# A change to a kernel

A Trainium2 kernel in raw Bass. Each change is traced through the code before it is run; then its result is given, and at the end why.

## The inputs

From the reference program:

~~~python
kernel_name = 'mk_gnn_resnorm_d2_gnn_r8_21c742'
_drawn_inputs = setup_inputs
def setup_inputs(seed: int=0):
    np.random.seed(seed)
    _w = jnp.asarray
    def _rec_inputs():
        import jax
        import jax.numpy as jnp
        _gk = jax.random.key(seed)
        x = -0.0003019 + 1 * jax.random.normal(jax.random.fold_in(_gk, 1), (2500, 1024), jnp.float32)
        src = jax.random.randint(jax.random.fold_in(_gk, 2), (80000,), 0, 2500, jnp.int32)
        dst = jnp.minimum((2500 * jax.random.uniform(jax.random.fold_in(_gk, 3), (80000,)) ** 2.0).astype(jnp.int32), 19999)
        _o = jnp.argsort(dst, stable=True)
        src = src[_o]
        dst = dst[_o]
        edge_weight = jax.random.uniform(jax.random.fold_in(_gk, 12), (80000,), jnp.float32, 0.0, 0.999998)
        return (x, src, dst, edge_weight)
    x, src, dst, edge_weight = _rec_inputs()
    def _L0_gnn_setup():
        import jax, jax.numpy as jnp
        import numpy as np
        N, IN_FEAT, OUT_FEAT, HEADS, E = (2500, 1024, 256, 4, 40000)
        NEG_SLOPE = 0.2
        key = jax.random.key(seed)
        k1, k2, k3, k4, k5, k6 = jax.random.split(key, 6)
        h = jax.random.normal(k1, (N, IN_FEAT), dtype=jnp.float32)
        src = jax.random.randint(k2, (E,), 0, N, dtype=jnp.int32)
        dst = jax.random.randint(k3, (E,), 0, N, dtype=jnp.int32)
        W = jax.random.normal(k4, (HEADS, IN_FEAT, OUT_FEAT), dtype=jnp.float32) * (1.0 / np.sqrt(IN_FEAT))
        a_l = jax.random.normal(k5, (HEADS, OUT_FEAT), dtype=jnp.float32) * (1.0 / np.sqrt(OUT_FEAT))
        a_r = jax.random.normal(k6, (HEADS, OUT_FEAT), dtype=jnp.float32) * (1.0 / np.sqrt(OUT_FEAT))
        return {'h': h, 'W': W, 'a_l': a_l, 'a_r': a_r, 'src': src, 'dst': dst}
    _L0_gnn_all = _L0_gnn_setup()
    _L0_gnn_in = {k: v for k, v in _L0_gnn_all.items() if k in ('W', 'a_l', 'a_r')}
    del _L0_gnn_all
    def _L1_gnn_setup():
        import jax, jax.numpy as jnp
        import numpy as np
        N_NODES = 2500
        N_EDGES = 40000
        F_IN = 1024
        F_OUT = 1024
        key = jax.random.key(seed)
        k1, k2, k3, k4, k5 = jax.random.split(key, 5)
        x = jax.random.normal(k1, (N_NODES, F_IN), dtype=jnp.float32)
        std = 1.0 / np.sqrt(F_OUT)
        W = jax.random.uniform(k2, (F_IN, F_OUT), minval=-std, maxval=std, dtype=jnp.float32)
        edge_w = jax.random.uniform(k3, (N_EDGES,), dtype=jnp.float32)
        src = jax.random.randint(k4, (N_EDGES,), 0, N_NODES, dtype=jnp.int32)
        dst = jax.random.randint(k5, (N_EDGES,), 0, N_NODES, dtype=jnp.int32)
        return {'x': x, 'W': W, 'edge_w': edge_w, 'src': src, 'dst': dst}
    _L1_gnn_all = _L1_gnn_setup()
    _L1_gnn_in = {k: v for k, v in _L1_gnn_all.items() if k in ('W',)}
    del _L1_gnn_all
    return {'x': x, 'src': src, 'dst': dst, 'edge_weight': edge_weight, 'L0_gnn_W': _L0_gnn_in['W'], 'L0_gnn_a_l': _L0_gnn_in['a_l'], 'L0_gnn_a_r': _L0_gnn_in['a_r'], 'L1_gnn_W': _L1_gnn_in['W']}
def setup_inputs(seed=0):
    import zlib
    import numpy as np
    out = dict(_drawn_inputs(seed))
    spreads = {}
    factors = {}
    for name, (base, spread) in spreads.items():
        noise = np.random.default_rng([zlib.crc32(name.encode()), seed]).standard_normal(out[name].shape)
        drawn = base * np.exp(spread * noise) if base else spread * noise
        out[name] = jnp.asarray(drawn.astype(out[name].dtype))
    for name, factor in factors.items():
        out[name] = (out[name] * factor).astype(out[name].dtype)
    return out
~~~

## The kernel

This version passes the check below. Parts that the changes do not touch are left out, as marked.

~~~python
import concourse.bass as bass
from concourse import mybir
from contextlib import ExitStack
def gat_gcn_resnorm(nc, x, src, dst, edge_weight, W0, a_l, a_r, W1, out):
    f32, f32r = mybir.dt.float32, mybir.dt.float32r
    bf16, f16, i32 = mybir.dt.bfloat16, mybir.dt.float16, mybir.dt.int32
    ALU, ACT, AX = mybir.AluOpType, mybir.ActivationFunctionType, mybir.AxisListType
    N, F = x.shape
    H, _, FH = W0.shape
    E = src.shape[0]
    T = 125
    NT = N // T
    KF = F // 128
    HALF = F // 2
    FA = FH + 1
    C = E // 128
    CB = C // T
    WD = 25
    WC = WD * NT
    WT = T // WD
    NW = N // WD
    SUBS = (13, 12)
    NS = len(SUBS)
    SUB0 = [sum(SUBS[:k]) for k in range(NS)]
    NB = 2 * NS * WT
    BATCH = 3
    PAIR = 2
    CPAD = C + 2 * PAIR - 1
    PARTS = 3
    R = PARTS * H
# ... lines 31 to 34 left out
    ROUNDS_MAX = NW * NS * C
    PER_TILE = WT * NS
# ... lines 37 to 45 left out
    x_t = x.rearrange("(t p) f -> t p f", p=T)
    out_t = out.rearrange("(t p) f -> t p f", p=T)
    def tile_of(dram, t):
        return dram[bass.ds(t, 1)].rearrange("o p f -> (o p) f")
    ctx = ExitStack()
    with ctx:
        def sem(name):
            return ctx.enter_context(nc.semaphore(name))
        SIZE = {f32: 4, f32r: 4, i32: 4, bf16: 2, f16: 2}
        BASE = (nc.sbuf_base + 31) // 32 * 32
        LIMIT = nc.sbuf_top - BASE
        class Region:
            def __init__(self, at):
                self.at = at
            def __call__(self, name, shape, dt=f32):
                n = SIZE[dt]
                for d in shape[1:]:
                    n *= d
                self.at = (self.at + 31) // 32 * 32
                t = nc.alloc_sbuf_tensor_at(name, shape, dt, offset=BASE + self.at)
                self.at += n
                assert self.at <= LIMIT, (name, self.at)
                return t
# ... lines 69 to 78 left out
        low = l0("low", [128, CPAD])
        weight = [l0(f"weight{j}", [128, CPAD]) for j in range(PARTS)]
        ranges = l0("ranges", [1, (NT + 1) * NB], i32)
        iota = l0("iota", [128, WC], f16)
        lane = l0("lane", [128, 1])
        rng = l0("rng", [128, 8])
        rng_i = l0("rng_i", [128, 2 * NS], i32)
        elr = l0("elr", [128, NT, 2 * H])
        part_f = l0("part_f", [128, NT, 2, H])
        elc = l0("elc", [128, NT, 2, 2 * R], bf16)
        lrow = l0("lrow", [128, NT, 2, T], bf16)
        block_mask = l0("block_mask", [128, H, T], bf16)
        z = l0("z", [T, NT, H, FA])
        after_z = l0.at
# ... lines 93 to 106 stand in the diff
        edge = prep("edge", [T, 9, CB, 128])
        w_raw = prep("w_raw", [128, KF, F])
        assert prep.at <= after_z
        prep1 = Region(after_z + 4 * KF * F)
        diag = prep1("diag", [T, 2 * CB, T])
# ... lines 112 to 114 left out
        agg = Region(after_z)
        count = agg("count", [T, 2, NT, T])
        wsum = agg("wsum", [T, NT, T])
        absent = agg("absent", [T, NT, WD])
        reach = agg("reach", [T, H, NT, WD])
        peak = agg("peak", [T, H, T])
        small = agg("small", [128, 12, H])
        q = agg("q", [T, 2, H])
        qc = agg("qc", [T, 2, 2 * R], bf16)
        qrow = agg("qrow", [128, 2, H, T], bf16)
        e_both = [agg(f"e_both{j}", [T, 2, H * T]) for j in range(2)]
        e_max = [agg(f"e_max{j}", [T, H * T]) for j in range(2)]
        prob = [agg(f"prob{j}", [T, H, T]) for j in range(4)]
        class Hots:
            def __init__(self, name, chunks):
                self.s = agg(f"{name}_s", [128, chunks, T], bf16)
                self.d = agg(f"{name}_d", [128, chunks, max(SUBS) * NT], bf16)
                self.w = [agg(f"{name}_w{j}", [128, chunks, T], bf16) for j in range(PARTS)]
        batch_hots = [Hots(f"batch{b}", BATCH) for b in range(2)]
        pair_hots = [Hots(f"pair{b}", PAIR) for b in range(2)]
# ... lines 135 to 142 stand in the diff
        w1_lo = l1p("w1_lo", [128, KF, HALF], f32r)
# ... lines 144 to 151 stand in the diff
        GS = NT // NG
        w2_hi = [l1a(f"w2_hi{g}", [T, GS, T], f32r) for g in range(NG)]
        w2_lo = [l1a(f"w2_lo{g}", [T, GS, T], f32r) for g in range(NG)]
        yres = [l1a(f"yres{b}", [T, F]) for b in range(2)]
        ysum = l1a("ysum", [T, F])
        ynew = l1a("ynew", [T, F])
        ps = ctx.enter_context(nc.psum_tensor("ps", [128, 8, 512], f32))
        COUNT, WSUM, SCORE = 4, 5, 6
        EL_BANKS = (0, 1, 2, 3, SCORE)
        assert 2 * NT == 8 * len(EL_BANKS)
        def bf_view(bank):
            return ps[:, bank, :].bitcast(bf16)
# ... lines 164 to 173 stand in the diff
        S = {n: sem(n) for n in names}
        block = ctx.enter_context(nc.Block())
        def load_bounds(eng, regs, tile):
            eng.load(regs, ranges[0:1, bass.ds(NB * tile, NB)])
        def first_of(eng, regs, n):
            return eng.snap(regs[2 * n], min_val=0, max_val=C - BATCH)
        def end_of(eng, regs, n):
            return eng.snap(regs[2 * n + 1], min_val=0, max_val=C)
        @block.sync
        def _(sp):
# ... lines 184 to 186 left out
            for b, arrived in enumerate((S["x0_in"], S["x1_in"])):
                sp.dma_start(xt[b][:, :], x_t[b]).then_inc(arrived, 16)
            for h in range(H):
                sp.dma_start(w_raw[:, :, h * FH:(h + 1) * FH],
# ... lines 191 to 206 stand in the diff
                sp.wait_ge(S["w2_out"], 16 * t + 16)
                sp.sem_inc(S["wsum_free"], 1)
            def rows_in_out(t):
                sp.wait_ge(S["xsum_made"], t + 1)
                sp.dma_start(tile_of(xraw_dram, t), xsum[:, :]).then_inc(S["xsum_out"], 16)
                sp.wait_ge(S["xsum_out"], 16 * t + 16)
                sp.sem_inc(S["xsum_free"], 1)
            def residual_in(t):
                sp.wait_ge(S["res_free"], t + 1)
                sp.dma_start(xres[:, :], tile_of(x_t, t)).then_inc(S["res_in"], 16)
            sp.sem_inc(S["wsum_free"], 1)
            sp.sem_inc(S["xsum_free"], 1)
            weights_out(0)
            with sp.Fori(0, NT - 1) as t:
                residual_in(t)
                weights_out(t + 1)
                rows_in_out(t)
# ... lines 224 to 238 stand in the diff
                        sp.dma_start(yt[b][:, :], tile_of(xraw_dram, 2 * i + b)).then_inc(arrived, 16)
            sp.wait_ge(S["sup_lo_made"], 2 * NT)
            sp.wait_ge(S["sup_hi_made"], 2 * NT)
            arrived1 = (S["w2_in0"], S["w2_in1"])
            def tile_in(t, b):
                sp.dma_start(w2_raw[b].rearrange("p s d -> p (s d)"), tile_of(w2_dram, t)).then_inc(arrived1[b], 16)
                sp.dma_start(yres[b][:, :], tile_of(xraw_dram, t)).then_inc(arrived1[b], 16)
            def tile_out(t):
                sp.wait_ge(S["l1_made"], t + 1)
                sp.dma_start(tile_of(out_t, t), ynew[:, :]).then_inc(S["l1_out"], 16)
                sp.wait_ge(S["l1_out"], 16 * t + 16)
                sp.sem_inc(S["l1_free"], 1)
            sp.sem_inc(S["l1_free"], 1)
# ... lines 252 to 262 left out
        def _(pool):
            n = [0]
            def link(ins):
                n[0] += 1
                ins.then_inc(S["const_self"], 1)
                pool.wait_ge(S["const_self"], n[0])
# ... lines 269 to 283 left out
            link(pool.memset(lrow[:], 0.0))
            pool.sem_inc(S["const_made"], 1)
            pool.wait_ge(S["z_kept"], NT)
            pool.wait_ge(S["z_kept_act"], NT)
# ... lines 288 to 294 stand in the diff
            batches = pool.alloc_register("pool_batches")
            pool.reg_mov(batches, 0)
            more = pool.alloc_register("pool_more")
            pairs = pool.alloc_register("pool_pairs")
            pool.reg_mov(pairs, 0)
            links = pool.alloc_register("pool_links")
            pool.reg_mov(links, 0)
            tops = pool.alloc_register("pool_tops")
            pool.reg_mov(tops, 0)
            def weigh(hots, c, chunks, done):
                pool.tensor_tensor(hots.w[2][:, :, :], hots.s[:, :, :],
# ... lines 306 to 312 stand in the diff
                pool.reg_add(more, regs[2 * n], BATCH)
# ... lines 314 to 323 stand in the diff
                                   elr[0:T, :, 0:H].rearrange("p s (h o) -> p h s o", o=1).to_broadcast([T, H, NT, WD]),
                                   ALU.add).then_inc(S["reach_made"], 1)
            def windows(a):
                for n in range(PER_TILE):
                    rest(n)
                    if n + 1 < PER_TILE:
                        batch(n + 1)
                    else:
                        load_bounds(pool, regs, a + 1)
                        batch(0)
                    if n >= NS and n % NS == 0:
                        reaches(a, n // NS - 1)
                reaches(a, WT - 1)
            def softmax_rows(a):
# ... lines 338 to 342 left out
                def link_a(ins):
# ... lines 344 to 347 left out
                    pool.wait_ge(S["chain_pool"], pool.snap(links, min_val=0, max_val=NT * POOL_LINKS) + n)
# ... lines 349 to 352 left out
                pool.wait_ge(S["top_made"], pool.snap(tops, min_val=0, max_val=NT) + 1)
# ... lines 354 to 368 left out
                pool.sem_inc(S["q_made"], 1)
# ... lines 370 to 381 left out
        def turn(pe, tiles, arrived, done, t, b, turned):
            pe.wait_ge(arrived[b], done)
            for k in range(KF):
                last = pe.transpose(ps[:, k // 4, (k % 4) * T:(k % 4 + 1) * T],
                                    tiles[b][:, k * 128:(k + 1) * 128], ident[0:T, 0:T])
            last.then_inc(turned, 1)
        @block.tensor
        def _(pe):
            pe.wait_ge(S["const_made"], 1)
            pe.wait_ge(S["edge_made"], 1)
            for a in range(2 + PARTS):
                if a == 4:
                    pe.wait_ge(S["edge_kept"], 1)
                for b in range(CB):
                    last = pe.transpose(ps[:, 2 * (a % 4) + b // 3, (b % 3) * T:(b % 3 + 1) * T], edge[:, 1 + a, b, :], ident[0:T, 0:T])
                last.then_inc(S["edge_turned"], 1)
            pe.wait_ge(S["diag_made"], 1)
            for a in range(2):
                for b in range(CB):
                    last = pe.matmul(ps[0:T, 2 + 2 * a + b // 3, (b % 3) * T:(b % 3 + 1) * T], ones[0:T, 0:T],
                                     diag[:, a * CB + b, :], start=True, stop=True)
            last.then_inc(S["range_spread"], 1)
# ... lines 404 to 406 left out
            def features(i, final):
                for b in range(2):
# ... lines 409 to 412 left out
                    for n in range(2):
                        pe.wait_ge(S["w_lo_made"], n + 1)
                        at = slice(n * HALF, (n + 1) * HALF)
                        for k in range(KF):
                            last = three_products(pe, ps[0:T, 2 + 2 * b + n, :], xT_hi[b][:, k, :], xT_lo[b][:, k, :],
                                                  w_hi[:, k, at], w_lo[:, k, at], k == 0, k == KF - 1)
                    last.then_inc(S["product"], 1)
# ... lines 420 to 426 left out
            pe.sem_inc(S["batch_used"], 2)
            pe.sem_inc(S["pair_used"], 2)
            pe.sem_inc(S["agg_done"], 4)
            regs = [pe.alloc_register(f"pe_bound{k}") for k in range(NB)]
            more = pe.alloc_register("pe_more")
            pairs = pe.alloc_register("pe_pairs")
            pe.reg_mov(pairs, 0)
            def count_chunks(hots, chunks, k, value, sems, first):
                made, w_act, w_pool, used = sems
                at = slice(SUB0[k] * NT, (SUB0[k] + SUBS[k]) * NT)
# ... lines 437 to 442 left out
                for c in range(chunks):
                    for j in range(PARTS):
                        last = pe.matmul(ps[0:T, WSUM, at], hots.w[j][:, c, :], hots.d[:, c, 0:SUBS[k] * NT],
                                         start=first and c == 0 and j == 0, stop=True, skip_group_check=True)
                last.then_inc(S[used], 1)
            def part_of_window(a, n):
                if n % NS == 0:
                    pe.wait_ge(S["bank_kept"], WT * a + n // NS + 1)
# ... lines 451 to 459 left out
            def turn_peaks(a):
                pe.wait_ge(S["peak_made"], a + 1)
                pe.wait_ge(S["bank_kept"], WT * a + WT + 1)
                for h in range(H):
                    last = pe.transpose(ps[0:T, COUNT, h * T:(h + 1) * T], peak[:, h, :], ident[0:T, 0:T])
                last.then_inc(S["peak_turned"], 1)
            def turn_logits(a):
                pe.wait_ge(S["q_made"], a + 1)
                for v in range(2):
                    last = pe.transpose(bf_view(WSUM)[0:2 * R, v * 128:v * 128 + T], qc[:, v, :], ident_b[0:T, 0:T])
                last.then_inc(S["q_turned"], 1)
            def scores(t, s):
                pe.wait_ge(S["exp_done"], NT * t + s + 1)
                for v in range(2):
                    last = pe.matmul(ps[0:T, SCORE + v, 0:H * T], lrow[:, s, v, :],
                                     qrow[:, v].rearrange("p h d -> p (h d)"), start=True, stop=True)
                last.then_inc(S["scores"], 1)
            def attend(t, s):
                pe.wait_ge(S["prob_done"], NT * t + s + 3)
                for h in range(H):
                    if s == 0:
                        pe.wait_ge(S["agg_kept"], H * t + h + 1)
                    last = pe.matmul(ps[0:T, h, 0:FA], prob[s % 4][:, h, :], z[:, s, h, :],
                                     start=(s == 0), stop=(s == NT - 1))
                last.then_inc(S["agg_done"], 1)
# ... lines 485 to 501 left out
            for n in range(PER_TILE):
                part_of_window(0, n)
                if n == 3:
                    pe.wait_ge(S["elc_made"], 1)
                    for m in range(2 * NT):
                        last = pe.transpose(bf_view(EL_BANKS[m // 8])[0:2 * R, (m % 8) * 128:(m % 8) * 128 + T],
                                            elc[0:T, m // 2, m % 2, :], ident_b[0:T, 0:T])
                    last.then_inc(S["el_turned"], 1)
# ... lines 510 to 515 left out
            with pe.Fori(0, NT - 1) as t:
                load_bounds(pe, regs, t + 1)
                tile(t, True)
            tile(NT - 1, False)
            pe.wait_ge(S["agg_kept"], H * NT + H)
# ... lines 521 to 527 stand in the diff
                    for b in range(2):
                        t = 2 * i + b
                        pe.wait_ge(S["yT_lo_made"], NT * n + t + 1)
                        if not (final and b):
                            pe.wait_ge(S["y_norm"], NT * n + t + 2)
                            turn(pe, yt, ys, 16 * (NT // 2) * n + 16 * i + 16 + 16 * b, t + 1, 1 - b, S["y_turned"])
                        for k in range(KF):
                            last = three_products(pe, ps[0:T, 2 + b, :], yT_hi[b][:, k, :], yT_lo[b][:, k, :],
                                                  w1_hi[:, k, :], w1_lo[:, k, :], k == 0, k == KF - 1)
                        last.then_inc(S["y_product"], 1)
                with pe.Fori(0, NT // 2 - 1) as i:
                    features1(i, False)
                features1(NT // 2 - 1, True)
            pe.wait_ge(S["sup_lo_made"], 2 * NT)
            pe.sem_inc(S["group_used"], NG)
            with pe.Fori(0, NT // 2) as i:
                for b in range(2):
                    t = 2 * i + b
                    pe.wait_ge(S["l1_agg_kept"], t + 1)
                    for g in range(NG):
# ... lines 548 to 556 stand in the diff
        def _(act):
            def turned_hi(turned, t, xT, made):
                act.wait_ge(turned, t)
                act.activation(xT.rearrange("p (a k) n -> p a (k n)", a=2), ps[:, 0:2, 0:KF // 2 * T], ACT.Copy).then_inc(made, 1)
            act.wait_ge(S["weights_in"], 16 * H)
            for n in range(2):
                at = slice(n * HALF, (n + 1) * HALF)
                act.activation(w_hi[:, :, at], w_raw[:, :, at], ACT.Copy).then_inc(S["w_hi_made"], 1)
            turned_hi(S["turned"], 1, xT_hi[0], S["xT_hi_made"])
            def features(i, final):
                for b in range(2):
                    t = 2 * i + b
                    if not (final and b):
                        turned_hi(S["turned"], t + 2, xT_hi[1 - b], S["xT_hi_made"])
                    act.wait_ge(S["product"], t + 1)
                    act.activation(z[:, bass.ds(t, 1), H // 2:, 0:FH].rearrange("p o h f -> p (o h) f"),
                                   ps[0:T, 3 + 2 * b, :].rearrange("p (h f) -> p h f", h=H // 2), ACT.Copy).then_inc(S["z_kept_act"], 1)
            with act.Fori(0, NT // 2 - 1) as i:
# ... lines 575 to 578 left out
            act.sem_inc(S["bank_kept"], 1)
            act.sem_inc(S["exp_done"], 1)
            regs = [act.alloc_register(f"act_bound{k}") for k in range(NB)]
            more = act.alloc_register("act_more")
            pairs = act.alloc_register("act_pairs")
# ... lines 584 to 601 stand in the diff
                if w == 0:
                    act.wait_ge(S["wsum_free"], a + 1)
                act.wait_ge(S["batch_used"], PER_TILE * a + NS * w + NS + 2)
                act.wait_ge(S["pair_used"], act.snap(pairs, min_val=0, max_val=ROUNDS_MAX) + 2)
                at = slice(w * WD, (w + 1) * WD)
                act.activation(count[:, bass.ds(par, 1), :, at].rearrange("p o s d -> p d (o s)"),
                               ps[0:T, COUNT, 0:WC].rearrange("p (d s) -> p d s", d=WD), ACT.Copy)
                act.activation(wsum[:, :, at].rearrange("p s d -> p d s"),
                               ps[0:T, WSUM, 0:WC].rearrange("p (d s) -> p d s", d=WD), ACT.Copy).then_inc(S["bank_kept"], 1)
            def exps(t, s):
                act.wait_ge(S["scores"], NT * t + s + 1)
                act.wait_ge(S["emax_done"], NT * t + s + 1)
                act.activation(e_both[s % 2][:, :, :], ps[0:T, SCORE:SCORE + 2, 0:H * T], ACT.Exp).then_inc(S["exp_done"], 1)
# ... lines 615 to 621 left out
            def tile(t, counting):
                for n, (s0, s1) in enumerate(SHARE):
                    if counting:
                        count_ahead(t + 1, n)
                    for s in range(s0, s1):
# ... lines 627 to 630 left out
                        if counting and s == s0 and n % NS == NS - 1:
                            keep_banks(t + 1, (t + 1) & 1, n // NS)
            load_bounds(act, regs, 0)
            batch(0, 0)
            for n in range(PER_TILE):
                count_ahead(0, n)
                if n % NS == NS - 1:
                    keep_banks(0, 0, n // NS)
            for s in range(AHEAD):
                exps(0, s)
            with act.Fori(0, NT - 1) as t:
                tile(t, True)
            tile(NT - 1, False)
# ... lines 644 to 649 stand in the diff
                        t = 2 * i + b
# ... lines 651 to 657 stand in the diff
                features1(NT // 2 - 1, True)
            act.wait_ge(S["sup_lo_made"], 2 * NT)
            arrived1 = (S["w2_in0"], S["w2_in1"])
            def split_hi(t, b, arrivals):
                act.wait_ge(arrived1[b], 32 * arrivals)
                for g in range(NG):
                    act.wait_ge(S["group_used"], NG * t + g + 1)
                    act.activation(w2_hi[g][:, :, :], w2_raw[b][:, GS * g:GS * g + GS, :], ACT.Copy).then_inc(S["w2_hi_made"], 1)
            def pair(i, final):
                for b in range(2):
                    t = 2 * i + b
                    if not (final and b):
# ... lines 670 to 677 left out
        def _(dve):
            n_chain = [0]
            def link(ins):
                n_chain[0] += 1
                ins.then_inc(S["chain"], 1)
                dve.wait_ge(S["chain"], n_chain[0])
# ... lines 684 to 704 left out
            dve.sem_inc(S["edge_made"], 1)
# ... lines 706 to 711 left out
            for a, to in enumerate((low, key, *weight)):
# ... lines 713 to 716 left out
                if a == 3:
                    dve.sem_inc(S["edge_kept"], 1)
                    dve.sem_inc(S["diag_made"], 1)
# ... lines 720 to 727 left out
            dve.sem_inc(S["edge_kept"], 1)
            def turned_lo(hi_made, value, xT_h, xT_l, made):
                dve.wait_ge(hi_made, value)
                dve.tensor_tensor(xT_l.rearrange("p (a k) n -> p a (k n)", a=2), ps[:, 0:2, 0:KF // 2 * T],
                                  xT_h.rearrange("p (a k) n -> p a (k n)", a=2).bitcast(f32), ALU.subtract).then_inc(made, 1)
            for n in range(2):
                at = slice(n * HALF, (n + 1) * HALF)
                dve.wait_ge(S["w_hi_made"], n + 1)
                dve.tensor_tensor(w_lo[:, :, at], w_raw[:, :, at], w_hi[:, :, at].bitcast(f32), ALU.subtract).then_inc(S["w_lo_made"], 1)
# ... lines 737 to 741 left out
            def find_ranges():
                for k in range(NS):
# ... lines 744 to 748 left out
                    link(dve.scalar_tensor_tensor(hit[0:NW, 0], iota_f[0:NW, 0:C], 1.0, hit[0:NW, 1], ALU.add, ALU.mult))
                    link(dve.tensor_reduce(rng[0:NW, 2:3], hit[0:NW, 0], AX.X, ALU.max))
                    link(dve.tensor_scalar(hit[0:NW, 0], iota_f[0:NW, 0:C], -1.0, 1.0 * C, ALU.mult, ALU.add))
                    link(dve.tensor_tensor(hit[0:NW, 0], hit[0:NW, 0], hit[0:NW, 1], ALU.mult))
                    link(dve.tensor_reduce(rng[0:NW, 3:4], hit[0:NW, 0], AX.X, ALU.max))
                    link(dve.tensor_scalar(rng[0:NW, 4:5], rng[0:NW, 3:4], -1.0, 1.0 * C, ALU.mult, ALU.add))
                    link(dve.tensor_scalar(rng[0:NW, 5:6], rng[0:NW, 4:5], 1.0 * (C - BATCH), None, ALU.min))
                    link(dve.tensor_scalar(rng[0:NW, 6:7], rng[0:NW, 5:6], 1.0 * BATCH, None, ALU.add))
                    link(dve.tensor_tensor(rng[0:NW, 6:7], rng[0:NW, 6:7], rng[0:NW, 2:3], ALU.max))
                    link(dve.tensor_copy(rng_i[0:NW, 2 * k:2 * k + 2], rng[0:NW, 5:7]))
                dve.sem_inc(S["range_out"], 1)
            def features(i, link_i, begin=False, final=False):
                for b in range(2):
# ... lines 762 to 773 stand in the diff
                        link_i(dve.tensor_tensor(prod.rearrange("p (h f) -> p h f", h=H), z_t,
                                                 acol[n][0:T].rearrange("p (h f) -> p h f", h=H), ALU.mult))
                        link_i(dve.tensor_reduce(elr[0:T, bass.ds(t, 1), n * H:(n + 1) * H].rearrange("p o h -> p (o h)"),
                                                 prod.rearrange("p (h f) -> p h f", h=H), AX.X, ALU.add))
            EL_LINKS = 8
            features(0, link, begin=True)
            with dve.Fori(1, NT // 2 - 1) as i:
                link_i, m = linker(EL_LINKS, i - 1)
                features(i, link_i)
# ... lines 783 to 789 stand in the diff
            dve.sem_inc(S["absent_made"], 1)
# ... lines 791 to 797 stand in the diff
            regs = [dve.alloc_register(f"dve_bound{k}") for k in range(NB)]
# ... lines 799 to 821 stand in the diff
                if n + 1 < PER_TILE:
                    batch(a, n + 1)
                else:
                    dve.wait_ge(S["batch_made"], PER_TILE * a + PER_TILE)
                    dve.wait_ge(S["pair_made"], dve.snap(pairs, min_val=0, max_val=ROUNDS_MAX) + 1)
                    link_t(dve.tensor_scalar(key[:, 0:C], key[:, 0:C], -1.0 * T * NT, None, ALU.add))
                    load_bounds(dve, regs, a + 1)
                    batch(a + 1, 0)
            def no_edge(a, par, w):
                dve.wait_ge(S["bank_kept"], WT * a + w + 2)
                dve.wait_ge(S["reach_made"], WT * a + w + 1)
                dve.tensor_scalar(absent[:, :, :], count[:, bass.ds(par, 1), :, w * WD:(w + 1) * WD].rearrange("p o s d -> p (o s) d"), 0.0, -BIG,
                                  ALU.is_equal, ALU.mult).then_inc(S["absent_made"], 1)
            def peaks(a, w):
                dve.wait_ge(S["reach_made"], WT * a + w + 2)
                dve.tensor_reduce(peak[:, :, w * WD:(w + 1) * WD], reach.rearrange("p h s d -> p h d s"), AX.X,
                                  ALU.max).then_inc(S["peak_part"], 1)
                if w == WT - 1:
                    dve.wait_ge(S["peak_part"], WT * a + WT + 1)
                    dve.sem_inc(S["peak_made"], 1)
# ... lines 842 to 845 left out
            def logits(a):
                dve.wait_ge(S["q_turned"], a + 1)
                for v in range(2):
                    last = dve.tensor_tensor(qrow[0:2 * R, v],
                                             bf_view(WSUM)[0:2 * R, v * 128:v * 128 + T].rearrange("p (o n) -> p o n", o=1).to_broadcast([2 * R, H, T]),
                                             block_mask[0:2 * R], ALU.mult)
                last.then_inc(S["qrow_made"], 1)
# ... lines 853 to 855 left out
            def probs(t, par, s):
# ... lines 857 to 859 left out
                dve.scalar_tensor_tensor(prob[s % 4][:, :, :], e_max[s % 2].rearrange("p (h d) -> p h d", h=H), 1.0,
                                         count[:, bass.ds(par, 1), s, :].to_broadcast([T, H, T]),
                                         ALU.min, ALU.mult).then_inc(S["prob_done"], 1)
            def rows(t, link_t):
# ... lines 864 to 869 left out
                dve.wait_ge(S["xsum_free"], t + 1)
                for h in range(H):
                    last = dve.scalar_tensor_tensor(xsum[:, h * FH:(h + 1) * FH], ps[0:T, h, 0:FH], small[0:T, 7, h:h + 1],
                                                    xres[:, h * FH:(h + 1) * FH], ALU.mult, ALU.add).then_inc(S["agg_kept"], 1)
                dve.wait_ge(S["agg_kept"], H * t + 2 * H)
                dve.sem_inc(S["xsum_made"], 1)
            def row_stats(t, link_t):
                for n in range(2):
                    link_t(dve.bn_stats(stats[0:T, n, :], xsum[:, n * HALF:(n + 1) * HALF]))
                dve.sem_inc(S["res_free"], 1)
# ... lines 880 to 910 left out
            def logit_parts():
                link(dve.tensor_copy(part_f[0:T, :, 0, :], elr[0:T, :, 0:H]))
                link(dve.tensor_scalar(part_f[0:T, :, 1, :], elr[0:T, :, 0:H], SLOPE, None, ALU.mult))
                for j in range(PARTS):
                    part = elc[0:T, :, :, R + j * H:R + (j + 1) * H]
                    link(dve.tensor_copy(part, part_f[0:T]))
                    if j < PARTS - 1:
                        link(dve.tensor_tensor(part_f[0:T], part_f[0:T], part, ALU.subtract))
                dve.sem_inc(S["elc_made"], 1)
            def keep_turned_parts():
                dve.wait_ge(S["el_turned"], 1)
                for n in range(2 * NT // 8):
                    link(dve.tensor_copy(lrow[0:2 * R, 4 * n:4 * n + 4].rearrange("p t v n -> p (t v) n"),
                                         bf_view(EL_BANKS[n])[0:2 * R, :].rearrange("p (a n) -> p a n", a=8)[:, :, 0:T]))
# ... lines 925 to 930 stand in the diff
                    logit_parts()
                if n == 5:
                    keep_turned_parts()
                if n >= NS and n % NS == 0:
                    no_edge(0, 0, n // NS - 1)
                if n >= NS and n % NS == 1:
                    peaks(0, n // NS - 1)
# ... lines 938 to 946 left out
            assert m[0] == LINKS, m[0]
# ... lines 948 to 952 left out
            dve.sem_inc(S["rstd_var"], 1)
            dve.wait_ge(S["rstd_std"], 1)
            link(dve.reciprocal(rstd[0:T, :], rstd[0:T, :]))
            dve.wait_ge(S["xsum_free"], NT + 1)
            def normed(t):
# ... lines 958 to 976 stand in the diff
                        t = 2 * i + b
                        if not (final and b):
                            turned_lo(S["yT_hi_made"], NT * n + t + 2, yT_hi[1 - b], yT_lo[1 - b], S["yT_lo_made"])
# ... lines 980 to 988 stand in the diff
                features1(NT // 2 - 1, True)
            dve.sem_inc(S["l1_agg_kept"], 2)
            dve.wait_ge(S["sup_lo_made"], 2 * NT)
            arrived1 = (S["w2_in0"], S["w2_in1"])
            def split_lo(t, b, arrivals):
                dve.wait_ge(arrived1[b], 32 * arrivals)
                for g in range(NG):
                    dve.wait_ge(S["w2_hi_made"], NG * t + g + 1)
                    dve.tensor_tensor(w2_lo[g][:, :, :], w2_raw[b][:, GS * g:GS * g + GS, :], w2_hi[g][:, :, :].bitcast(f32),
                                      ALU.subtract).then_inc(S["w2_lo_made"], 1)
            def rows1(t, b, link_1):
                mean, r = normed(t)
                link_1(dve.tensor_scalar(yres[b][:, :], yres[b][:, :], mean, r, ALU.subtract, ALU.mult))
                dve.wait_ge(S["group_used"], NG * t + 2 * NG)
                for n in range(2):
                    last = dve.tensor_tensor(ysum[:, n * HALF:(n + 1) * HALF], ps[0:T, 2 * b + n, :],
# ... lines 1005 to 1008 left out
                dve.sem_inc(S["l1_agg_kept"], 1)
# ... lines 1010 to 1014 left out
                dve.tensor_scalar(ynew[:, :], ysum[:, :], moments1[0:T, 0:1], spread[0:T, 2:3], ALU.subtract,
                                  ALU.mult).then_inc(S["l1_made"], 1)
# ... lines 1017 to 1031 left out
def kernel(**inputs):
# ... lines 1033 to 1037 left out
    for name in _INS:
        a = np.ascontiguousarray(inputs[name])
        arrays[f"in_{name}"] = a
        args.append(nc.dram_tensor(f"in_{name}", a.shape, mybir.dt.from_np(a.dtype), kind="ExternalInput").ap())
# ... lines 1042 to 1045 left out
~~~

## The check

Each version is built for the chip and then run in the instruction-level simulator with its race detector on. The run must end, and the outputs must be finite and agree with the reference within bounds. A version can fail by a data race, a semaphore race, a deadlock, NaN or inf, wrong values, a read of memory that it has not written, or a refusal by the build. The simulator fills memory that was never written with NaN and refuses most reads of bytes that still belong to an earlier tile.

## Change 1, to the kernel above

~~~diff
--- before.py
+++ after.py
@@ -93,14 +93,14 @@
         prodp = Region(after_z)
         w_hi = prodp("w_hi", [128, KF, F], f32r)
         w_lo = prodp("w_lo", [128, KF, F], f32r)
-        acol = [prodp(f"acol{n}", [128, F]) for n in range(2)]
-        prod = prodp("prod", [T, F])
         xt = [prodp(f"xt{b}", [T, F]) for b in range(2)]
         xT_hi = [prodp(f"xT_hi{b}", [128, KF, T], f32r) for b in range(2)]
         xT_lo = [prodp(f"xT_lo{b}", [128, KF, T], f32r) for b in range(2)]
         hit = prodp("hit", [128, 2, C])
         spread_r = prodp("spread_r", [128, 2, C])
         iota_f = prodp("iota_f", [128, C])
+        acol = [prodp(f"acol{n}", [128, F]) for n in range(2)]
+        prod = prodp("prod", [T, F])
         prep = Region(after_z - 4 * NT * H * FA)
         raw_i = prep("raw_i", [T, 2, CB, 128], i32)
         whi_r = prep("parts_b", [T, CB, 128], bf16)
@@ -135,8 +135,12 @@
         xres = agg("xres", [T, F])
         xsum = agg("xsum", [T, F])
         l1 = Region(every.at)
-        sup_hi = l1("sup_hi", [T, NT, F], f32r)
-        sup_lo = l1("sup_lo", [T, NT, F], f32r)
+        assert agg.at <= prodp.at - 4 * 3 * F
+        sup_hi, sup_lo = [], []
+        for n in range(2):
+            sup_hi.append(l1(f"sup_hi{n}", [T, NT, HALF], f32r))
+            second_lo = l1.at
+            sup_lo.append(l1(f"sup_lo{n}", [T, NT, HALF], f32r))
         after_sup = l1.at
         l1p = Region(after_sup)
         w1_hi = l1p("w1_hi", [128, KF, HALF], f32r)
@@ -144,8 +148,8 @@
         yt = [l1p(f"yt{b}", [T, F]) for b in range(2)]
         yT_hi = [l1p(f"yT_hi{b}", [128, KF, T], f32r) for b in range(2)]
         yT_lo = [l1p(f"yT_lo{b}", [128, KF, T], f32r) for b in range(2)]
-        w1raw = Region(l1p.at - 4 * 4 * KF * T)
-        w1_raw = w1raw("w1_raw", [128, KF // 2, HALF])
+        w1_raw = [Region(max(agg.at, (LIMIT - 4 * KF * HALF) // 32 * 32))("w1_raw0", [128, KF, HALF]),
+                  Region(second_lo)("w1_raw1", [128, KF, HALF])]
         l1a = Region(after_sup)
         w2_raw = [l1a(f"w2_raw{b}", [T, NT, T]) for b in range(2)]
         NG = 4
@@ -164,10 +168,10 @@
         names = """edges_in weights_in attn_in const_made const_self range_out range_in
             edge_made edge_turned edge_kept diag_made range_spread w_hi_made w_lo_made elr_made
             x0_in x1_in turned xT_hi_made xT_lo_made product z_kept z_kept_act elc_made el_turned lrow_made
-            batch_made batch_w_act batch_w_pool batch_used pair_made pair_w_act pair_w_pool pair_used bank_kept absent_made reach_made peak_part wsum_free w2_out
+            batch_s_made batch_made batch_w_act batch_w_pool batch_used pair_s_made pair_made pair_w_act pair_w_pool pair_used bank_kept absent_made reach_made peak_part wsum_free w2_out
             peak_made peak_turned top_made q_made q_turned qrow_made scores exp_done emax_done prob_done
             agg_done agg_kept res_in res_free xsum_made xsum_out xsum_free chain chain_pool
-            rstd_var rstd_std w1_in w1_split
+            rstd_var rstd_std w1_in0 w1_in1 w1_hi_made w1_split
             y0_in y1_in y_norm y_turned yT_hi_made yT_lo_made y_product sup_hi_made sup_lo_made
             w2_in0 w2_in1 w2_hi_made w2_lo_made group_used l1_agg l1_agg_kept l1_var l1_std l1_made l1_out
             l1_free""".split()
@@ -191,16 +195,20 @@
                              W0[h].rearrange("(k p) f -> p k f", p=128)).then_inc(S["weights_in"], 16)
             for n, a in enumerate((a_l, a_r)):
                 sp.dma_start(acol[n][:, :], a.rearrange("(o h) f -> o (h f)", o=1).to_broadcast([128, F])).then_inc(S["attn_in"], 16)
+            with sp.Fori(1, NT // 2) as i:
+                for b, arrived in enumerate((S["x0_in"], S["x1_in"])):
+                    sp.wait_ge(S["turned"], 2 * i + b - 1)
+                    sp.dma_start(xt[b][:, :], tile_of(x_t, 2 * i + b)).then_inc(arrived, 16)
             sp.wait_ge(S["range_out"], 1)
             sp.dma_start(range_dram, rng_i[0:NW, :]).then_inc(S["range_in"], 16)
             sp.wait_ge(S["range_in"], 16)
             sp.dma_start(ranges[:, 0:NT * NB], range_dram.rearrange("(o w) r -> o (w r)", o=1)).then_inc(S["range_in"], 16)
-            with sp.Fori(1, NT // 2) as i:
-                for b, arrived in enumerate((S["x0_in"], S["x1_in"])):
-                    sp.wait_ge(S["turned"], 2 * i + b - 1)
-                    sp.dma_start(xt[b][:, :], tile_of(x_t, 2 * i + b)).then_inc(arrived, 16)
+            def w1_half_in(n):
+                sp.dma_start(w1_raw[n][:, :, :], W1.rearrange("(k p) f -> p k f", p=128)[:, :, n * HALF:(n + 1) * HALF]).then_inc(S[f"w1_in{n}"], 16)
             sp.wait_ge(S["z_kept"], NT)
             sp.wait_ge(S["z_kept_act"], NT)
+            sp.wait_ge(S["elr_made"], 1)
+            w1_half_in(0)
             def weights_out(t):
                 sp.wait_ge(S["bank_kept"], WT * t + WT + 1)
                 sp.dma_start(tile_of(w2_dram, t), wsum.rearrange("p s d -> p (s d)")).then_inc(S["w2_out"], 16)
@@ -224,15 +232,9 @@
             residual_in(NT - 1)
             rows_in_out(NT - 1)
             sp.wait_ge(S["rstd_var"], 1)
+            sp.wait_ge(S["xsum_free"], NT + 1)
+            w1_half_in(1)
             for n in range(2):
-                for m in range(2):
-                    if 2 * n + m:
-                        sp.wait_ge(S["w1_split"], 2 * n + m)
-                    if n and not m:
-                        sp.wait_ge(S["sup_lo_made"], NT)
-                        sp.wait_ge(S["sup_hi_made"], NT)
-                    sp.dma_start(w1_raw[:, :, :],
-                                 W1.rearrange("(m k p) f -> m p k f", m=2, p=128)[m, :, :, n * HALF:(n + 1) * HALF]).then_inc(S["w1_in"], 16)
                 with sp.Fori(0, NT // 2) as i:
                     for b, arrived in enumerate((S["y0_in"], S["y1_in"])):
                         sp.wait_ge(S["y_turned"], NT * n + 2 * i + b + 1)
@@ -288,7 +290,6 @@
             link(pool.memset(qc[:], 1.0))
             link(pool.memset(qrow[:], 0.0))
             pool.sem_inc(S["const_made"], 1)
-            pool.wait_ge(S["elr_made"], 1)
             pool.wait_ge(S["range_in"], 32)
             pool.sem_inc(S["reach_made"], 1)
             regs = [pool.alloc_register(f"pool_bound{k}") for k in range(NB)]
@@ -306,7 +307,7 @@
                                    weight[2][:, bass.ds(c, chunks)].rearrange("p (c o) -> p c o", o=1).to_broadcast([128, chunks, T]),
                                    ALU.mult).then_inc(done, 1)
             def batch(n):
-                pool.wait_ge(S["batch_made"], pool.snap(batches, min_val=0, max_val=NW * NS) + 1)
+                pool.wait_ge(S["batch_s_made"], pool.snap(batches, min_val=0, max_val=NW * NS) + 1)
                 pool.reg_add(batches, batches, 1)
                 weigh(batch_hots[n % 2], first_of(pool, regs, n), BATCH, S["batch_w_pool"])
             def rest(n):
@@ -314,10 +315,11 @@
                 with pool.If_lt(more, regs[2 * n + 1]):
                     with pool.Fori(pool.snap(more, min_val=BATCH, max_val=C), end_of(pool, regs, n), 2 * PAIR) as c:
                         for b in range(2):
-                            pool.wait_ge(S["pair_made"], pool.snap(pairs, min_val=0, max_val=ROUNDS_MAX) + 2)
+                            pool.wait_ge(S["pair_s_made"], pool.snap(pairs, min_val=0, max_val=ROUNDS_MAX) + 2)
                             pool.reg_add(pairs, pairs, 1)
                             weigh(pair_hots[b], pool.snap(c + b * PAIR, min_val=0, max_val=CPAD - PAIR), PAIR, S["pair_w_pool"])
             def reaches(a, w):
+                pool.wait_ge(S["elr_made"], 1)
                 pool.wait_ge(S["absent_made"], WT * a + w + 2)
                 pool.wait_ge(S["peak_part"], WT * a + w + 1)
                 pool.tensor_tensor(reach[:, :, :, :], absent.rearrange("p (o s) d -> p o s d", o=1).to_broadcast([T, H, NT, WD]),
@@ -521,7 +523,6 @@
             ys = (S["y0_in"], S["y1_in"])
             pe.sem_inc(S["y_turned"], 2)
             for n in range(2):
-                pe.wait_ge(S["w1_split"], 2 * n + 2)
                 pe.wait_ge(S["y_norm"], NT * n + 1)
                 turn(pe, yt, ys, 16 * (NT // 2) * n + 16, 0, 0, S["y_turned"])
                 def features1(i, final):
@@ -548,9 +549,8 @@
                         pe.wait_ge(S["w2_lo_made"], NG * t + g + 1)
                         for s in range(GS):
                             for n in range(2):
-                                at = slice(n * HALF, (n + 1) * HALF)
                                 last = three_products(pe, ps[0:T, 2 * b + n, :], w2_hi[g][:, s, :], w2_lo[g][:, s, :],
-                                                      sup_hi[:, GS * g + s, at], sup_lo[:, GS * g + s, at],
+                                                      sup_hi[n][:, GS * g + s, :], sup_lo[n][:, GS * g + s, :],
                                                       g == 0 and s == 0, g == NG - 1 and s == GS - 1)
                         last.then_inc(S["group_used"], 1)
         @block.scalar
@@ -584,18 +584,18 @@
             act.reg_mov(pairs, 0)
             def weigh(hots, c, chunks, done):
                 for i in range(chunks):
-                    for j in range(2):
+                    for j in range(1 if chunks == PAIR and i == 0 else 0, 2):
                         last = act.activation(hots.w[j][:, i, :], hots.s[:, i, :], ACT.Copy, scale=weight[j][:, bass.ds(c + i, 1)])
                 last.then_inc(done, 1)
             def batch(a, n):
-                act.wait_ge(S["batch_made"], PER_TILE * a + n + 1)
+                act.wait_ge(S["batch_s_made"], PER_TILE * a + n + 1)
                 weigh(batch_hots[n % 2], first_of(act, regs, n), BATCH, S["batch_w_act"])
             def rest(n):
                 act.reg_add(more, regs[2 * n], BATCH)
                 with act.If_lt(more, regs[2 * n + 1]):
                     with act.Fori(act.snap(more, min_val=BATCH, max_val=C), end_of(act, regs, n), 2 * PAIR) as c:
                         for b in range(2):
-                            act.wait_ge(S["pair_made"], act.snap(pairs, min_val=0, max_val=ROUNDS_MAX) + 2)
+                            act.wait_ge(S["pair_s_made"], act.snap(pairs, min_val=0, max_val=ROUNDS_MAX) + 2)
                             weigh(pair_hots[b], c + b * PAIR, PAIR, S["pair_w_act"])
                             act.reg_add(pairs, pairs, 1)
             def keep_banks(a, par, w):
@@ -644,6 +644,12 @@
             act.wait_ge(S["rstd_var"], 1)
             act.activation(rstd[0:T, :], rstd[0:T, :], ACT.Sqrt).then_inc(S["rstd_std"], 1)
             for n in range(2):
+                act.wait_ge(S[f"w1_in{n}"], 16)
+                act.wait_ge(S["y_product"], NT) if n else act.wait_ge(S["xsum_free"], NT + 1)
+                for m in range(2):
+                    at = slice(m * KF // 2, (m + 1) * KF // 2)
+                    act.activation(w1_hi[:, at, :], w1_raw[n][:, at, :], ACT.Copy).then_inc(S["w1_hi_made"], 1)
+                act.wait_ge(S["w1_split"], 2 * n + 2)
                 turned_hi(S["y_turned"], NT * n + 3, yT_hi[0], S["yT_hi_made"])
                 def features1(i, final):
                     for b in range(2):
@@ -651,7 +657,7 @@
                         if not (final and b):
                             turned_hi(S["y_turned"], NT * n + t + 4, yT_hi[1 - b], S["yT_hi_made"])
                         act.wait_ge(S["y_product"], NT * n + t + 1)
-                        act.activation(sup_hi[:, bass.ds(t, 1), n * HALF:(n + 1) * HALF].rearrange("p o f -> p (o f)"),
+                        act.activation(sup_hi[n][:, bass.ds(t, 1), :].rearrange("p o f -> p (o f)"),
                                        ps[0:T, 2 + b, :], ACT.Copy).then_inc(S["sup_hi_made"], 1)
                 with act.Fori(0, NT // 2 - 1) as i:
                     features1(i, False)
@@ -762,12 +768,15 @@
                     t = 2 * i + b
                     if not (final and b):
                         turned_lo(S["xT_hi_made"], t + 2, xT_hi[1 - b], xT_lo[1 - b], S["xT_lo_made"])
-                    if begin and b == 0:
+                    if begin and b == 1:
                         find_ranges()
                     dve.wait_ge(S["product"], t + 1)
-                    z_t = z[:, bass.ds(t, 1), :, 0:FH].rearrange("p o h f -> p (o h) f")
                     dve.tensor_copy(z[:, bass.ds(t, 1), 0:H // 2, 0:FH].rearrange("p o h f -> p (o h) f"),
                                     ps[0:T, 2 + 2 * b, :].rearrange("p (h f) -> p h f", h=H // 2)).then_inc(S["z_kept"], 1)
+                    if not (final and b):
+                        el_er(t, link_i)
+            def el_er(t, link_i):
+                    z_t = z[:, bass.ds(t, 1), :, 0:FH].rearrange("p o h f -> p (o h) f")
                     dve.wait_ge(S["z_kept"], t + 1)
                     dve.wait_ge(S["z_kept_act"], t + 1)
                     for n in range(2):
@@ -783,7 +792,6 @@
             assert m[0] == EL_LINKS, m[0]
             n_chain[0] += EL_LINKS * (NT // 2 - 2)
             features(NT // 2 - 1, link, final=True)
-            dve.sem_inc(S["elr_made"], 1)
             dve.wait_ge(S["z_kept_act"], NT)
             dve.wait_ge(S["const_made"], 2)
             dve.wait_ge(S["range_in"], 32)
@@ -791,7 +799,7 @@
             dve.sem_inc(S["peak_part"], 1)
             dve.sem_inc(S["res_free"], 1)
             dve.sem_inc(S["agg_kept"], H)
-            for signal in ("pair_made", "pair_w_act", "pair_w_pool"):
+            for signal in ("pair_s_made", "pair_made", "pair_w_act", "pair_w_pool"):
                 dve.sem_inc(S[signal], 1)
             dve.sem_inc(S["prob_done"], 2)
             dve.sem_inc(S["emax_done"], 2)
@@ -799,23 +807,28 @@
             more = dve.alloc_register("dve_more")
             pairs = dve.alloc_register("dve_pairs")
             dve.reg_mov(pairs, 0)
-            def make_hots(hots, c, chunks, n, done):
+            def make_hots(hots, c, chunks, n, done_s, done):
                 w, k = n // NS, n % NS
+                if chunks == PAIR:
+                    dve.tensor_scalar(hots.w[0][:, 0, :], iota[:, 0:T], low[:, bass.ds(c, 1)], weight[0][:, bass.ds(c, 1)],
+                                      ALU.is_equal, ALU.mult)
                 for i in range(chunks):
-                    dve.tensor_scalar(hots.s[:, i, :], iota[:, 0:T], low[:, bass.ds(c + i, 1)], None, ALU.is_equal)
+                    last = dve.tensor_scalar(hots.s[:, i, :], iota[:, 0:T], low[:, bass.ds(c + i, 1)], None, ALU.is_equal)
+                last.then_inc(done_s, 1)
+                for i in range(chunks):
                     last = dve.tensor_scalar(hots.d[:, i, 0:SUBS[k] * NT], iota[:, 0:SUBS[k] * NT],
                                              1.0 * (w * WD + SUB0[k]) * NT, key[:, bass.ds(c + i, 1)], ALU.add, ALU.is_equal)
                 last.then_inc(done, 1)
             def batch(a, n):
                 dve.wait_ge(S["batch_used"], PER_TILE * a + n + 1)
-                make_hots(batch_hots[n % 2], first_of(dve, regs, n), BATCH, n, S["batch_made"])
+                make_hots(batch_hots[n % 2], first_of(dve, regs, n), BATCH, n, S["batch_s_made"], S["batch_made"])
             def rest(n):
                 dve.reg_add(more, regs[2 * n], BATCH)
                 with dve.If_lt(more, regs[2 * n + 1]):
                     with dve.Fori(dve.snap(more, min_val=BATCH, max_val=C), end_of(dve, regs, n), 2 * PAIR) as c:
                         for b in range(2):
                             dve.wait_ge(S["pair_used"], dve.snap(pairs, min_val=0, max_val=ROUNDS_MAX) + 1)
-                            make_hots(pair_hots[b], c + b * PAIR, PAIR, n, S["pair_made"])
+                            make_hots(pair_hots[b], c + b * PAIR, PAIR, n, S["pair_s_made"], S["pair_made"])
                             dve.reg_add(pairs, pairs, 1)
             def count_ahead(a, n, link_t):
                 rest(n)
@@ -925,6 +938,8 @@
                 dve.sem_inc(S["lrow_made"], 1)
             load_bounds(dve, regs, 0)
             batch(0, 0)
+            el_er(NT - 1, link)
+            dve.sem_inc(S["elr_made"], 1)
             for n in range(PER_TILE):
                 count_ahead(0, n, link)
                 if n == 1:
@@ -958,19 +973,18 @@
                 return moments[0:T, bass.ds(t, 1), 0:1].rearrange("p o m -> p (o m)"), rstd[0:T, bass.ds(t, 1)]
             ys = (S["y0_in"], S["y1_in"])
             for n in range(2):
-                for m in range(2):
-                    dve.wait_ge(S["w1_in"], 16 * (2 * n + m) + 16)
-                    at = slice(m * KF // 2, (m + 1) * KF // 2)
-                    link(dve.tensor_copy(w1_hi[:, at, :], w1_raw[:, :, :]))
-                    link(dve.tensor_tensor(w1_lo[:, at, :], w1_raw[:, :, :], w1_hi[:, at, :].bitcast(f32), ALU.subtract))
-                    dve.sem_inc(S["w1_split"], 1)
                 def norm(t, b, count_in):
                     dve.wait_ge(ys[b], count_in)
                     mean, r = normed(t)
                     dve.tensor_scalar(yt[b][:, :], yt[b][:, :], mean, r, ALU.subtract, ALU.mult).then_inc(S["y_norm"], 1)
                 first_in = 16 * (NT // 2) * n + 16
-                for b in range(2):
-                    norm(b, b, first_in)
+                norm(0, 0, first_in)
+                for m in range(2):
+                    dve.wait_ge(S["w1_hi_made"], 2 * n + m + 1)
+                    at = slice(m * KF // 2, (m + 1) * KF // 2)
+                    dve.tensor_tensor(w1_lo[:, at, :], w1_raw[n][:, at, :], w1_hi[:, at, :].bitcast(f32),
+                                      ALU.subtract).then_inc(S["w1_split"], 1)
+                norm(1, 1, first_in)
                 turned_lo(S["yT_hi_made"], NT * n + 1, yT_hi[0], yT_lo[0], S["yT_lo_made"])
                 def features1(i, final):
                     for b in range(2):
@@ -980,9 +994,8 @@
                         if not final:
                             norm(t + 2, b, first_in + 16 * i + 16)
                         dve.wait_ge(S["sup_hi_made"], NT * n + t + 1)
-                        at = slice(n * HALF, (n + 1) * HALF)
-                        dve.tensor_tensor(sup_lo[:, bass.ds(t, 1), at].rearrange("p o f -> p (o f)"), ps[0:T, 2 + b, :],
-                                          sup_hi[:, bass.ds(t, 1), at].rearrange("p o f -> p (o f)").bitcast(f32),
+                        dve.tensor_tensor(sup_lo[n][:, bass.ds(t, 1), :].rearrange("p o f -> p (o f)"), ps[0:T, 2 + b, :],
+                                          sup_hi[n][:, bass.ds(t, 1), :].rearrange("p o f -> p (o f)").bitcast(f32),
                                           ALU.subtract).then_inc(S["sup_lo_made"], 1)
                 with dve.Fori(0, NT // 2 - 1) as i:
                     features1(i, False)
~~~

### Trace

**Step 1, the hunks.**
- Layout: `acol`, `prod` move to the end of `prodp`.
- `sup_hi`/`sup_lo` become four half tensors. `w1_raw` becomes two full halves at new addresses.
- Semaphores: `batch_s_made`, `pair_s_made`, `w1_in0`, `w1_in1` and `w1_hi_made` are new; `w1_in` goes.
- SP: x loads precede the range transfer. W1 half 0 loads after `elr_made`, half 1 after `xsum_free`.
- Pool: the `elr_made` wait moves into `reaches`; hots wait on the `_s_made` names.
- PE: the `w1_split` wait is removed; sup indexing changes.
- ACT: skips one pair weight, makes `w1_hi`.
- DVE: `find_ranges` at b==1, `el_er` split out with tile 19 deferred, `make_hots` split, W1 split reordered.

**Step 2, `prodp` in bytes.** `w_hi`+`w_lo` 65536, `xt` 8192, `xT_hi` 8000, `xT_lo` 8000, `hit` 5000 padded to 5024, `spread_r` 5024, `iota_f` 2500 padded to 2528, `acol` 8192, `prod` 4096: 114592. The old order ended at 114564, with `iota_f` last and unpadded. `z` takes 82240 = 2570·32 bytes, so `after_z` is a multiple of 32; the old end lay 4 past such a multiple, the new end on the next one. A limit that is a multiple of 32 and admitted the old end admits the new one. The exact limit is not printed.

**Step 3, does `agg` reach `acol`?** `count` 20000, `wsum` 10000, `absent` 2000, `reach` 8000, `peak` 2000, smalls about 320, `qrow` 2000, `e_both` 8000, `e_max` 4000, `prob` 8000, batch hots about 9.2 K, pair hots about 6.2 K, `xres`/`xsum` 8192: about 88 K. `acol` begins at 102304, which is `prodp.at - 4 * 3 * F`. The new assert holds, so the deferred `el_er(NT - 1, link)` after `batch(0, 0)` uses bytes no `agg` buffer owns.

**Step 4, what `agg` now covers.** It lies on `w_hi`, `w_lo`, `xt`, `xT_hi` and most of `xT_lo`. Pool memsets follow `z_kept` and `z_kept_act` at NT, so the products are finished. DVE hots follow `const_made` 2, which Pool raises after those waits.

**Step 5, `w1_raw[0]`.** Size 8·512·4 = 16384, ending at the limit. Since `prodp` fits, it starts no lower than about offset 98208: on `spread_r`'s tail, `iota_f`, `acol`, `prod`. Its load waits `elr_made`, raised after the linked `el_er`, so these are dead. It is clear of `agg` by `max(agg.at, ...)`. Against `l1p`: sups 163840, `w1_hi`/`w1_lo` 32768, `yt` 8192, so `yt` ends at every+204800. `prodp` ends beyond every+226 K, since l0 alone adds about 112 K; hence the raw half begins past `yt`. It does lie on parts of `yT`. First `yT_hi` write: ACT after `act.wait_ge(S["w1_split"], 2 * n + 2)`; `yT_lo` follows DVE's wait for `yT_hi_made`, which ACT raises behind that wait. Both raw readers are then finished.

**Step 6, `w1_raw[1]`.** `second_lo` is last set before `sup_lo1`, every+122880. That area holds `count`/`wsum` during aggregation. SP waits `rstd_var` and `xsum_free`; its own `w2_out` waits ended the `wsum` reads, and DVE's `count` reads precede `rstd_var`. In half 0 nothing writes `sup_lo1`. In half 1 DVE writes it only after both `w1_lo` subtractions, which follow `w1_hi_made` 3 and 4.

**Step 7, SP order.** x loads wait `turned` 1 to 18; could they need the range transfer? PE, ACT and DVE features do not; DVE waits `range_in` 32 only after features. `range_out` is raised by DVE in trip 0 without waiting for SP. No cycle.

**Step 8, `find_ranges` at b==1.** Its first operand lines (744–748) are left out. The printed part uses `hit`, `iota_f`, `rng`, untouched by tile 0's `el_er`. If it read PSUM banks 2–5 directly, the products could overwrite them even at the old place; `spread_r` exists as the copy, and `edge_kept` is raised ahead. No printed line makes the later place worse.

**Step 9, link counts.** A mid trip: two tiles × two n × two links = 8 = `EL_LINKS`. The last call runs `el_er` for 18 only; tile 19 uses `link` later, counted in `n_chain`. It waits `z_kept` 20 and `z_kept_act` 20, both reachable.

**Step 10, `elr` readers.** `reaches` waits `elr_made`; `logit_parts` follows linked `el_er` on DVE. Pool work before it (`weigh`) does not use `elr`. `elr_made` needs nothing of `reaches`, so no deadlock.

**Step 11, pair hots.** Round r waits `pair_used` ≥ r+1 from seed 2: round 2 needs round 0 used. DVE then writes `w[0][:,0]`, the two s, raises `pair_s_made`, the d, raises `pair_made`. ACT skips exactly i=0, j=0 for PAIR=2; batches (3) keep all six. Seeds of 1 match the `+ 2` waits. PE's waits (437–442) are left out, but its tuple names `made`; Trainium's VectorE queue is strict FIFO per the Trainium skill's PSUM page, so d's completion covers `w[0]`. Both pointer scalars are fp32, so they have the same dtype, as the skill's VectorE page requires. The product is the same one-hot times weight.

**Step 12, layer 1 half 0.** `xsum_free` reaches 1+20 = NT+1. ACT writes `w1_hi` (over old hots, `prob`), after `rstd_var`. DVE: norm 0, `w1_hi_made` 1 and 2, `w1_split` 2, norm 1. PE turns on `y_norm` 1, `y_turned` = 3; ACT needs `w1_split` 2, which needs only ACT's own copies and DVE's norm 0. No cycle. PE's removed wait: first product waits `yT_lo_made` 1, issued on DVE after `w1_lo`, after ACT's `w1_hi`.

**Step 13, half 1.** yt[0] loads at `y_turned` 21 (tile 18 turned), yt[1] at 22. `y_norm` 21 lets PE turn into banks 0,1, whose tile 19 was read by `yT_lo_made` 20, waited by PE. ACT overwrites `w1_hi` after `y_product` 20; DVE's `w1_lo` follows `w1_hi_made` 3. `y_turned` 23 matches. Bank 2 reuse: `yT_lo_made` 21 follows `sup_lo` of tile 18.

**Step 14, final phase.** `sup_hi[n][:, GS*g+s, :]` is the former slice. `l1a` writers still wait `sup_lo_made` 2·NT.

**Step 15, weighing.** No fault followed. The riskiest access is the early W1 load onto `acol`/`prod`, closed by `sp.wait_ge(S["elr_made"], 1)`; next is its overlap with `yT`, closed by ACT's `w1_split` wait. The unseen lines leave some doubt; the version is forecast to pass.

Verdict before the run: it passes the check (chance of passing: 82 in 100).

### Result

The version passed the check.

## Why change 1 passed

A near version failed with a semaphore race:

~~~text
SemaphoreRace: SP (I-261) increments semaphore 163:w1_in from 16 to 32 and is not ordered after Activation (I-6726)'s wait for it >= 16, which can be met by SP (I-207) (incremented it to 16) and also by this update: on hardware the wait may pass after either.
~~~

From that version to this one:

~~~diff
--- before.py
+++ after.py
@@ -172,5 +172,5 @@
             peak_made peak_turned top_made q_made q_turned qrow_made scores exp_done emax_done prob_done
             agg_done agg_kept res_in res_free xsum_made xsum_out xsum_free chain chain_pool
-            rstd_var rstd_std w1_in w1_hi_made w1_split
+            rstd_var rstd_std w1_in0 w1_in1 w1_hi_made w1_split
             y0_in y1_in y_norm y_turned yT_hi_made yT_lo_made y_product sup_hi_made sup_lo_made
             w2_in0 w2_in1 w2_hi_made w2_lo_made group_used l1_agg l1_agg_kept l1_var l1_std l1_made l1_out
@@ -205,5 +205,5 @@
             sp.dma_start(ranges[:, 0:NT * NB], range_dram.rearrange("(o w) r -> o (w r)", o=1)).then_inc(S["range_in"], 16)
             def w1_half_in(n):
-                sp.dma_start(w1_raw[n][:, :, :], W1.rearrange("(k p) f -> p k f", p=128)[:, :, n * HALF:(n + 1) * HALF]).then_inc(S["w1_in"], 16)
+                sp.dma_start(w1_raw[n][:, :, :], W1.rearrange("(k p) f -> p k f", p=128)[:, :, n * HALF:(n + 1) * HALF]).then_inc(S[f"w1_in{n}"], 16)
             sp.wait_ge(S["z_kept"], NT)
             sp.wait_ge(S["z_kept_act"], NT)
@@ -645,5 +645,5 @@
             act.activation(rstd[0:T, :], rstd[0:T, :], ACT.Sqrt).then_inc(S["rstd_std"], 1)
             for n in range(2):
-                act.wait_ge(S["w1_in"], 16 * n + 16)
+                act.wait_ge(S[f"w1_in{n}"], 16)
                 act.wait_ge(S["y_product"], NT) if n else act.wait_ge(S["xsum_free"], NT + 1)
                 for m in range(2):
~~~

The early W1 load could most easily have broken. `w1_half_in(0)` is issued before the aggregation loop, and `w1_half_in(1)` after SP's `rstd_var` and `xsum_free` waits. ACT's first wait sits behind `rstd_var` too. No printed line makes SP's second load follow ACT's wait for the first, or the first load's increment.

In the near version both loads raise `w1_in`, and the run reports that SP (I-261) takes it from 16 to 32 unordered with Activation (I-6726)'s wait for 16. The three differing places declare `w1_in0 w1_in1`, make the load increment `S[f"w1_in{n}"]`, and make ACT wait `act.wait_ge(S[f"w1_in{n}"], 16)`. Each semaphore then has one DMA and one threshold, so no other increment can meet the wait.

The deciding rule is behind the message: a wait must not be meetable by a further increment that is ordered neither after it nor after the increments that it counted. The DMA page gives the chip's side: DMAs in flight that share a semaphore can fill each other's count. Whether the near version would read stale bytes on a chip was not run.

The kernel before the change also shared one `w1_in`, but there SP waited `sp.wait_ge(S["w1_split"], 2 * n + m)` before each later load, after DVE had waited and read.

The trace in hindsight. The forecast was right. Steps 5, 6, 12 and 13 decided it: the new raw halves and the reordered W1 split are closed by `elr_made`, `xsum_free`, `w1_split` and `y_product`. The trace listed `w1_in0` and `w1_in1` in step 1 but never tested why two semaphores are needed, the fault the near version shows.

On recount, one sentence of step 7 is false: `range_out` is not raised without waiting for SP. At `b == 1` `find_ranges()` follows `turned_lo(S["xT_hi_made"], t + 2, ...)`, a wait for 3, which is tile 2, and SP loads that tile's x in its `Fori`. Its conclusion of no cycle still holds, because the diff puts that loop ahead of `sp.wait_ge(S["range_out"], 1)`; in the old SP order the two engines would have waited for each other. Steps 5 and 6 rest on left-out region lines for the base of the layout, step 8 on left-out reads in `find_ranges`, step 11 on left-out PE waits. The pass settles those doubts for the simulator only.

To carry over. When a change moves a DMA earlier and drops the waits that separated it from the next DMA on the same semaphore, check that the second increment is still ordered after the consumer's wait for the first or after the first DMA's increment, or that each DMA has its own semaphore.
